# A change to a kernel

A Trainium2 kernel in raw Bass. Each change is traced through the code before it is run; then its result is given, and at the end why.

## The inputs

From the reference program:

~~~python
kernel_name = 'mk_perceiver_d1_seqx_r8_2a6f53'
~~~

The reference program's inputs, by name, type and shape:

~~~text
x: float32 [32, 64, 256]
ctx_2048: float32 [32, 1601, 256]
mask_BxS2_bk0: bool [32, 1601]
L0_attn_in_proj_w: float32 [1344, 256]
L0_attn_conv_w: float32 [768, 1, 4]
L0_attn_conv_b: float32 [768]
L0_attn_dt_bias: float32 [64]
L0_attn_A_log: float32 [64]
L0_attn_D: float32 [64]
L0_attn_norm_w: float32 [512]
L0_attn_out_proj_w: float32 [256, 512]
L0_ffn_gate_weight: float32 [32, 256]
L0_ffn_gate_up_proj: float32 [32, 192, 256]
L0_ffn_down_proj: float32 [32, 256, 96]
~~~

## The kernel

This version passes the check below. Parts that the changes do not touch are left out, as marked.

~~~python
from contextlib import ExitStack
import concourse.bass as bass
from concourse import mybir
F32 = mybir.dt.float32
I32 = mybir.dt.int32
U32 = mybir.dt.uint32
U8 = mybir.dt.uint8
ALU = mybir.AluOpType
ACT = mybir.ActivationFunctionType
AX = mybir.AxisListType
P = 128
D = 256
# ... lines 13 to 15 left out
TILES = TOK // P
TB = P // SEQ
CHUNKS = -(-CTX // P)
LAST = CHUNKS - 1
LAST_ROWS = CTX - LAST * P
INTER, STATE, HEADS, HD, TAPS = 512, 128, 64, 8, 4
CONV = INTER + 2 * STATE
CB = CONV // P
IB = INTER // P
PROJ = INTER + CONV + HEADS
LEVELS = (32, 16, 8, 4, 2, 1)
NL = len(LEVELS)
EXPERTS, TOP, EI, KEEP = 32, 8, 96, 0.8
GE = 4
GROUPS = EXPERTS // GE
# ... lines 31 to 34 left out
def build(nc, x, ctx, ctx_t, mask_t, w_in, conv_w, conv_b, dt_bias, a_log, skip_d, norm_w, w_out,
          w_router, w_gu, w_down, c_ident, c_sum, c_mask, c_expert, out):
    with ExitStack() as stack:
        def sb(name, shape, dt=F32):
# ... lines 39 to 44 stand in the diff
        level_sum = sb("level_sum", [P, NL, P])
        level_mask = sb("level_mask", [P, NL, P])
# ... lines 47 to 51 left out
        conv_w_sb = sb("conv_w_sb", [P, CB, TAPS])
        conv_b_sb = sb("conv_b_sb", [P, CB])
# ... lines 54 to 111 left out
        flags_ready = sem("flags_ready")
        ln1_step = sem("ln1_step")
# ... lines 114 to 151 stand in the diff
                sp.dma_start(x_all[:], x.rearrange("(t p) d -> p t d", p=P)).then_inc(x_loaded, 16)
                sp.wait_ge(mask_cleared, 1)
                sp.dma_start(mask_u8[:, 0:LAST, :],
                             mask_t[0:LAST * P, :].rearrange("(c p) b -> p c b", p=P)).then_inc(mask_loaded, 16)
                sp.dma_start(mask_u8[0:LAST_ROWS, LAST, :], mask_t[LAST * P:CTX, :]).then_inc(mask_loaded, 16)
                sp.wait_ge(flags_ready, 1)
                sp.wait_ge(ones_col, 1)
                with sp.Fori(0, TILES // 2) as j:
                    for p in range(2):
                        t = j * 2 + p
                        def load(c):
                            n = P if c < LAST else LAST_ROWS
                            sp.dma_start(ctx_t_sb[p][c][:, :, :, 0:n],
                                         ctx_t[t].rearrange("b (k p) m -> p b k m", p=P)[:, :, :, c * P:c * P + n]
                                         ).then_inc(ctx_loaded[p], 16)
# ... lines 167 to 173 stand in the diff
                                load(c)
            @block.gpsimd
            def _(pool):
                pool.memset(mask_u8[:], 0).then_inc(mask_cleared, 1)
                pool.memset(ones[:], 1.0).then_inc(ones_set, 1)
                pool.memset(minus_half[:], -0.5).then_inc(half_set, 1)
                for p in range(2):
                    for c in range(CHUNKS):
                        last = pool.memset(ctx_sb[p][c][:, :, D:D + 1], 1.0)
                last.then_inc(ones_col, 1)
                pool.wait_ge(half_set, 1)
# ... lines 185 to 193 stand in the diff
                dve.wait_ge(mask_loaded, 32)
                dve.tensor_copy(mask_f[:], mask_u8[:].rearrange("p c b -> p (c b)")).then_inc(mask_ready, 1)
# ... lines 196 to 216 left out
                n_sub = dve.alloc_register("dve_chunks_shifted")
                dve.reg_mov(n_max, 0)
# ... lines 219 to 233 stand in the diff
                                out=col_max[0:n, cols], in0=ps_s[c][0:n, cols],
                                scalar=mask_bias[0:n, c, bass.ds(t * TB + b, 1)], in1=col_max[0:n, cols],
# ... lines 236 to 253 stand in the diff
                            cols = slice(b * SEQ, (b + 1) * SEQ)
                            last = dve.scalar_tensor_tensor(
# ... lines 256 to 258 left out
                        last.then_inc(shifted, 1)
                    shift(LAST)
# ... lines 261 to 285 stand in the diff
                act.dma_start(ident[:], c_ident).then_inc(const_loaded, 16)
                act.dma_start(level_sum[:], c_sum).then_inc(const_loaded, 16)
                act.dma_start(level_mask[:], c_mask).then_inc(const_loaded, 16)
                act.dma_start(expert_no[:], c_expert).then_inc(const_loaded, 16)
                act.dma_start(w_in_sb[:], w_in.rearrange("(k p) n -> p k n", p=P)).then_inc(const_loaded, 16)
                act.dma_start(w_out_sb[:], w_out.rearrange("(k p) n -> p k n", p=P)).then_inc(const_loaded, 16)
                act.dma_start(w_router_sb[:], w_router.rearrange("(k p) n -> p k n", p=P)).then_inc(const_loaded, 16)
                act.dma_start(conv_w_sb[:], conv_w.rearrange("(k p) n -> p k n", p=P)).then_inc(const_loaded, 16)
                act.dma_start(conv_b_sb[:], conv_b).then_inc(const_loaded, 16)
                act.dma_start(dt_bias_sb[:], dt_bias).then_inc(const_loaded, 16)
                act.dma_start(neg_a[:], a_log).then_inc(const_loaded, 16)
                act.dma_start(half_d[:], skip_d).then_inc(const_loaded, 16)
                act.dma_start(norm_sb[:], norm_w).then_inc(const_loaded, 16)
                n_exp = act.alloc_register("act_chunks_exped")
                act.reg_mov(n_exp, 0)
# ... lines 301 to 315 stand in the diff
                    exponent(LAST)
# ... lines 317 to 323 stand in the diff
                pe.wait_ge(mask_ready, 1)
                pe.wait_ge(ones_set, 1)
                pe.matmul(ps_count, ones[:, 0:1], mask_f[:], start=True, stop=True).then_inc(counted, 1)
                pe.matmul(ps_fence, ones[:], ones[:, 0:2], start=True, stop=True).then_inc(gathered, 1)
                pe.wait_ge(const_loaded, 13 * 16)
                n_s = pe.alloc_register("pe_chunks_scored")
                n_pv = pe.alloc_register("pe_chunks_summed")
                n_ld = [pe.alloc_register(f"pe_chunks_loaded{p}") for p in range(2)]
                for r in (n_s, n_pv, *n_ld):
                    pe.reg_mov(r, 0)
                total = TILES * CHUNKS
                pe.wait_ge(flags_ready, 1)
# ... lines 336 to 342 stand in the diff
                        pe.reg_add(n_ld[p], n_ld[p], 1)
                        for c in range(LAST):
# ... lines 345 to 351 stand in the diff
                                for k in range(KD):
                                    pe.matmul(ps_s[c][0:n, b * SEQ:(b + 1) * SEQ],
# ... lines 354 to 356 left out
                            pe.reg_add(n_s, n_s, 1)
                        score(LAST)
                        for c in range(LAST):
# ... lines 360 to 373 stand in the diff
                                                 ctx_sb[p][c][0:n, b, :], start=(c == LAST), stop=(c == LAST),
                                                 skip_group_check=True)
                            pe.reg_add(n_pv, n_pv, 1)
                            return last
                        gather(LAST)
                        for c in range(LAST):
# ... lines 380 to 390 stand in the diff
                        last.then_inc(dt_projected, 1)
        phase.close()
        w_gu_sb = sb("w_gu_sb", [P, KD, EXPERTS, 2 * EI])
        w_down_sb = sb("w_down_sb", [P, GROUPS * HB, D])
# ... lines 395 to 406 left out
        conv = tmp("conv", [P, CB, P])
        conv_tanh = tmp("conv_tanh", [P, CB, P])
        act2 = tmp("act2", [P, CB, P])
        decay = tmp("decay", [P, NL, HEADS])
        g_masked = tmp("g_masked", [P, NL, P])
# ... lines 412 to 415 left out
        xdec = tmp("xdec", [P, NL - 1, INTER])
# ... lines 417 to 452 left out
        ps_decay = bank[4][:, 0:NL * HEADS].rearrange("p (j h) -> p j h", h=HEADS)
# ... lines 454 to 458 left out
            return ps_conv[m // 4][:, m % 4, :]
        def by_head(a):
# ... lines 461 to 507 stand in the diff
                for n, e in enumerate(range(0, EXPERTS, 8)):
                    sp.dma_start(w_gu_sb[:, :, e:e + 8, :],
                                 w_gu.rearrange("(k p) e f -> p k e f", p=P)[:, :, e:e + 8, :]).then_inc(gu_loaded, 16)
                sp.dma_start(w_down_sb[:], w_down.rearrange("(n p) d -> p n d", p=P)).then_inc(down_loaded, 16)
            @block.scalar
            def _(act):
                act.activation(neg_a[:], neg_a[:], ACT.Exp).then_inc(a_exp, 1)
                act.activation(step_abs[:], dt_flat, ACT.Abs).then_inc(z_abs, 1)
                act.wait_ge(z_abs, 1)
                act.activation(step_exp[:], step_abs[:], ACT.Exp, scale=-1.0).then_inc(z_exp, 1)
# ... lines 518 to 560 stand in the diff
                dve.wait_ge(z_log, 1)
                dve.scalar_tensor_tensor(out=dt_flat, in0=dt_flat, scalar=0.0, in1=step_log[:],
# ... lines 563 to 575 left out
                                      ).then_inc(step_done, 1)
                dve.wait_ge(step_done, 6 + IB)
# ... lines 578 to 655 stand in the diff
                    then(dve.max(top[:], r_prob[:]))
                    waited(dve)
# ... lines 658 to 675 left out
                    assert steps[0] == ROUTER_STEPS
            @block.tensor
# ... lines 678 to 731 stand in the diff
        phase.close()
        phase = stack.enter_context(ExitStack())
# ... lines 734 to 737 left out
        ht = tmp("ht", [P, 2, GW])
        ps_gate_e = [bank[0][:, 0:GW], bank[1][:, 0:GW]]
# ... lines 740 to 782 stand in the diff
                                           ALU.mult).then_inc(weighted, 1)
            @block.vector
# ... lines 785 to 796 stand in the diff
                pe.wait_ge(gu_loaded, 64)
                pe.wait_ge(down_loaded, 16)
# ... lines 799 to 807 stand in the diff
                                                 w_gu_sb[:, k, g * GE:(g + 1) * GE, f:f + EI],
# ... lines 809 to 823 stand in the diff
                        last.then_inc(summed if g == GROUPS - 1 else downed, 1)
                    for g in range(GROUPS + 2):
                        if g < GROUPS:
                            project(g)
                        if g >= 2:
# ... lines 829 to 834 stand in the diff
def level_constants():
    import numpy as np
    at = np.arange(P)
    total = np.zeros((P, NL, P), np.float32)
    mask = np.zeros((P, NL, P), np.float32)
    for j, half in enumerate(LEVELS):
        block = at // (2 * half)
        second = at % (2 * half) >= half
        middle = block * 2 * half + half - 1
        k, tok = at[:, None], at[None, :]
        same = block[:, None] == block[None, :]
        after = same & second[None, :] & (k > middle[None, :]) & (k <= tok)
        before = same & ~second[None, :] & (k > tok) & (k <= middle[None, :])
        total[:, j, :] = after | before
        mask[:, j, :] = 0.25 * (same & ~second[:, None] & second[None, :])
    return total, mask
def kernel(x, ctx_2048, mask_BxS2_bk0, L0_attn_in_proj_w, L0_attn_conv_w, L0_attn_conv_b, L0_attn_dt_bias,
# ... lines 852 to 857 left out
    total, mask = level_constants()
    ctx = a(ctx_2048).reshape(TILES, TB, CTX, D)
    arrays = {
# ... lines 861 to 865 left out
        "conv_w": a(L0_attn_conv_w).reshape(CONV, TAPS),
        "conv_b": a(L0_attn_conv_b).reshape(CB, P).T,
# ... lines 868 to 876 left out
        "c_sum": total,
# ... lines 878 to 888 left out
~~~

## The check

Each version is built for the chip and then run in the instruction-level simulator with its race detector on. The run must end, and the outputs must be finite and agree with the reference within bounds. A version can fail by a data race, a semaphore race, a deadlock, NaN or inf, wrong values, a read of memory that it has not written, or a refusal by the build. The simulator fills memory that was never written with NaN and refuses most reads of bytes that still belong to an earlier tile.

## Change 1, to the kernel above

~~~diff
--- before.py
+++ after.py
@@ -39,6 +39,14 @@
             return stack.enter_context(nc.sbuf_tensor(name, shape, dt))
         def sem(name):
             return stack.enter_context(nc.semaphore(name))
+        fresh = []
+        def loop_sem(name):
+            fresh.append(sem(name))
+            return fresh[-1]
+        def start_loop_sems(eng):
+            for s in fresh:
+                eng.sem_inc(s, 1)
+            fresh.clear()
         bank = [stack.enter_context(nc.psum_tensor(f"bank{n}", [P, 512], F32)) for n in range(8)]
         ident = sb("ident", [P, P])
         ones = sb("ones", [P, P])
@@ -114,38 +122,42 @@
         ln1_rstd = sem("ln1_rstd")
         ones_col = sem("ones_col")
         ctx_loaded = [sem("ctx_loaded0"), sem("ctx_loaded1")]
-        gathered = sem("gathered")
-        q_normed = sem("q_normed")
-        q_turned = sem("q_turned")
-        q_ready = sem("q_ready")
-        scored = sem("scored")
-        max_cleared = sem("max_cleared")
-        chunk_maxed = sem("chunk_maxed")
-        max_turned = sem("max_turned")
-        q_maxed = sem("q_maxed")
-        diag_ready = sem("diag_ready")
-        rows_ready = sem("rows_ready")
-        rows_copied = sem("rows_copied")
-        shifted = sem("shifted")
-        exped = sem("exped")
-        denom_ready = sem("denom_ready")
-        weight_ready = sem("weight_ready")
-        x2_ready = sem("x2_ready")
-        ln2_stats = sem("ln2_stats")
-        ln2_moments = sem("ln2_moments")
-        ln2_var = sem("ln2_var")
-        ln2_rstd = sem("ln2_rstd")
-        ln2_normed = sem("ln2_normed")
-        ln2_turned = sem("ln2_turned")
-        ln2_ready = sem("ln2_ready")
-        xt_kept = sem("xt_kept")
-        dt_projected = sem("dt_projected")
+        gathered = loop_sem("gathered")
+        q_normed = loop_sem("q_normed")
+        q_turned = loop_sem("q_turned")
+        q_ready = loop_sem("q_ready")
+        scored = loop_sem("scored")
+        max_cleared = loop_sem("max_cleared")
+        chunk_maxed = loop_sem("chunk_maxed")
+        max_turned = loop_sem("max_turned")
+        q_maxed = loop_sem("q_maxed")
+        diag_ready = loop_sem("diag_ready")
+        rows_ready = loop_sem("rows_ready")
+        rows_copied = loop_sem("rows_copied")
+        shifted = loop_sem("shifted")
+        exped = loop_sem("exped")
+        denom_ready = loop_sem("denom_ready")
+        weight_ready = loop_sem("weight_ready")
+        x2_ready = loop_sem("x2_ready")
+        ln2_stats = loop_sem("ln2_stats")
+        ln2_moments = loop_sem("ln2_moments")
+        ln2_var = loop_sem("ln2_var")
+        ln2_rstd = loop_sem("ln2_rstd")
+        ln2_normed = loop_sem("ln2_normed")
+        ln2_turned = loop_sem("ln2_turned")
+        ln2_ready = loop_sem("ln2_ready")
+        xt_kept = loop_sem("xt_kept")
+        dt_projected = loop_sem("dt_projected")
         dt_biased = sem("dt_biased")
         def active(eng, c, t):
             return eng.value_load(flags[0:1, bass.ds(t + c * TILES, 1)], min_val=0, max_val=1)
         wait_taken = sem("wait_taken")
         def waited(eng):
             eng.sem_inc(wait_taken, 1)
+        with nc.Block() as block:
+            @block.sync
+            def _(sp):
+                start_loop_sems(sp)
         with nc.Block() as block:
             @block.sync
             def _(sp):
@@ -167,7 +179,7 @@
                             sp.dma_start(ctx_sb[p][c][0:n, :, 0:D],
                                          ctx[t, :, c * P:c * P + n, :].rearrange("b m d -> m b d")
                                          ).then_inc(ctx_loaded[p], 16)
-                        sp.wait_ge(gathered, t)
+                        sp.wait_ge(gathered, after(t))
                         load(LAST)
                         for c in range(LAST):
                             with sp.If(active(sp, c, t) > 0):
@@ -185,9 +197,9 @@
                 pool.wait_ge(ln1_step, 3)
                 pool.tensor_tensor(rstd1[:], var1[:], minus_half[:], ALU.pow).then_inc(ln1_rstd, 1)
                 with pool.Fori(0, TILES) as t:
-                    pool.wait_ge(ln2_var, t + 1)
+                    pool.wait_ge(ln2_var, after(t + 1))
                     pool.tensor_tensor(rstd[:], var_eps[:], minus_half[:, 0:1], ALU.pow).then_inc(ln2_rstd, 1)
-                    pool.wait_ge(ln2_ready, t + 1)
+                    pool.wait_ge(ln2_ready, after(t + 1))
                     pool.tensor_copy(xt_all[:, t, :], xt[:].rearrange("p k m -> p (k m)")).then_inc(xt_kept, 1)
             @block.vector
             def _(dve):
@@ -219,15 +231,15 @@
                 dve.reg_mov(n_sub, 0)
                 total = TILES * CHUNKS
                 with dve.Fori(0, TILES) as t:
-                    dve.wait_ge(q_turned, t)
+                    dve.wait_ge(q_turned, after(t))
                     dve.tensor_scalar(xn[:], x_all[:, t, :], moments1[:, t, 0:1], rstd1[:, bass.ds(t, 1)],
                                       ALU.subtract, ALU.mult).then_inc(q_normed, 1)
                     dve.memset(col_max[:], -MASKED).then_inc(max_cleared, 1)
-                    dve.wait_ge(max_cleared, t + 1)
+                    dve.wait_ge(max_cleared, after(t + 1))
                     def take_max(c):
                         n = P if c < LAST else LAST_ROWS
                         v = dve.snap(n_max, min_val=0, max_val=total)
-                        dve.wait_ge(chunk_maxed, v)
+                        dve.wait_ge(chunk_maxed, after(v))
                         for b in range(TB):
                             cols = slice(b * SEQ, (b + 1) * SEQ)
                             last = dve.scalar_tensor_tensor(
@@ -236,18 +248,18 @@
                                 op0=ALU.add, op1=ALU.max)
                         last.then_inc(chunk_maxed, 1)
                         dve.reg_add(n_max, n_max, 1)
-                    dve.wait_ge(scored, t + 1)
+                    dve.wait_ge(scored, after(t + 1))
                     waited(dve)
                     take_max(LAST)
                     for c in range(LAST):
                         with dve.If(active(dve, c, t) > 0):
                             take_max(c)
-                    dve.wait_ge(max_turned, t + 1)
+                    dve.wait_ge(max_turned, after(t + 1))
                     dve.tensor_reduce(q_max[:], ps_max, AX.X, ALU.max).then_inc(q_maxed, 1)
-                    dve.wait_ge(q_maxed, t + 1)
+                    dve.wait_ge(q_maxed, after(t + 1))
                     dve.tensor_scalar(max_diag[:], ident[:], q_max[:, 0:1], None, ALU.mult).then_inc(diag_ready, 1)
                     dve.tensor_scalar(valid[:], q_max[:], -0.5 * MASKED, None, ALU.is_gt)
-                    dve.wait_ge(rows_copied, t + 1)
+                    dve.wait_ge(rows_copied, after(t + 1))
                     def shift(c):
                         n = P if c < LAST else LAST_ROWS
                         for b in range(TB):
@@ -261,25 +273,25 @@
                     for c in range(LAST):
                         with dve.If(active(dve, c, t) > 0):
                             shift(c)
-                    dve.wait_ge(gathered, t + 2)
+                    dve.wait_ge(gathered, after(t + 2))
                     dve.reciprocal(denom[:], ps_o[:, D:D + 1]).then_inc(denom_ready, 1)
-                    dve.wait_ge(denom_ready, t + 1)
+                    dve.wait_ge(denom_ready, after(t + 1))
                     dve.tensor_tensor(weight[:], denom[:], valid[:], ALU.mult).then_inc(weight_ready, 1)
-                    dve.wait_ge(weight_ready, t + 1)
+                    dve.wait_ge(weight_ready, after(t + 1))
                     dve.scalar_tensor_tensor(out=x_all[:, t, :], in0=ps_o[:, 0:D], scalar=weight[:, 0:1],
                                              in1=x_all[:, t, :], op0=ALU.mult, op1=ALU.add).then_inc(x2_ready, 1)
-                    dve.wait_ge(x2_ready, t + 1)
+                    dve.wait_ge(x2_ready, after(t + 1))
                     waited(dve)
                     dve.bn_stats(stats[:], x_all[:, t, :]).then_inc(ln2_stats, 1)
-                    dve.wait_ge(ln2_stats, t + 1)
+                    dve.wait_ge(ln2_stats, after(t + 1))
                     waited(dve)
                     dve.bn_aggr(moments[:], stats[:]).then_inc(ln2_moments, 1)
-                    dve.wait_ge(ln2_moments, t + 1)
+                    dve.wait_ge(ln2_moments, after(t + 1))
                     dve.tensor_scalar(var_eps[:], moments[:, 1:2], EPS, None, ALU.add).then_inc(ln2_var, 1)
-                    dve.wait_ge(ln2_rstd, t + 1)
+                    dve.wait_ge(ln2_rstd, after(t + 1))
                     dve.tensor_scalar(xn[:], x_all[:, t, :], moments[:, 0:1], rstd[:, 0:1],
                                       ALU.subtract, ALU.mult).then_inc(ln2_normed, 1)
-                    dve.wait_ge(dt_projected, t + 1)
+                    dve.wait_ge(dt_projected, after(t + 1))
                     dve.tensor_tensor(dt_all[:, t, :], ps_dt, dt_bias_sb[:], ALU.add).then_inc(dt_biased, 1)
             @block.scalar
             def _(act):
@@ -301,15 +313,15 @@
                 total = TILES * CHUNKS
                 act.wait_ge(flags_ready, 1)
                 with act.Fori(0, TILES) as t:
-                    act.wait_ge(q_turned, t + 1)
-                    act.wait_ge(xt_kept, t)
+                    act.wait_ge(q_turned, after(t + 1))
+                    act.wait_ge(xt_kept, after(t))
                     act.copy(xt[:], ps_qt).then_inc(q_ready, 1)
-                    act.wait_ge(rows_ready, t + 1)
+                    act.wait_ge(rows_ready, after(t + 1))
                     act.copy(max_rows[:], ps_rows).then_inc(rows_copied, 1)
                     def exponent(c):
                         n = P if c < LAST else LAST_ROWS
                         v = act.snap(n_exp, min_val=0, max_val=total)
-                        act.wait_ge(shifted, v + 1)
+                        act.wait_ge(shifted, after(v + 1))
                         act.activation(probs[0:n, c, :], probs[0:n, c, :], ACT.Exp, scale=D ** -0.5
                                        ).then_inc(exped, 1)
                         act.reg_add(n_exp, n_exp, 1)
@@ -317,7 +329,7 @@
                     for c in range(LAST):
                         with act.If(active(act, c, t) > 0):
                             exponent(c)
-                    act.wait_ge(ln2_turned, t + 1)
+                    act.wait_ge(ln2_turned, after(t + 1))
                     act.copy(xt[:], ps_xt).then_inc(ln2_ready, 1)
             @block.tensor
             def _(pe):
@@ -336,7 +348,7 @@
                 with pe.Fori(0, TILES // 2) as j:
                     for p in range(2):
                         t = j * 2 + p
-                        pe.wait_ge(q_normed, t + 1)
+                        pe.wait_ge(q_normed, after(t + 1))
                         for k in range(KD):
                             last = pe.transpose(ps_qt[:, k, :], xn[:, k * P:(k + 1) * P], ident[:])
                         last.then_inc(q_turned, 1)
@@ -345,7 +357,7 @@
                             f = active(pe, c, t)
                             pe.reg_add(n_ld[p], n_ld[p], f)
                         pe.wait_ge(ctx_loaded[p], pe.snap(n_ld[p], min_val=0, max_val=total) * 32)
-                        pe.wait_ge(q_ready, t + 1)
+                        pe.wait_ge(q_ready, after(t + 1))
                         def score(c):
                             n = P if c < LAST else LAST_ROWS
                             for b in range(TB):
@@ -360,14 +372,14 @@
                             with pe.If(active(pe, c, t) > 0):
                                 score(c)
                         pe.matmul(ps_fence, ones[:], ones[:, 0:2], start=True, stop=True).then_inc(scored, 1)
-                        pe.wait_ge(chunk_maxed, pe.snap(n_s, min_val=0, max_val=total))
+                        pe.wait_ge(chunk_maxed, after(pe.snap(n_s, min_val=0, max_val=total)))
                         pe.transpose(ps_max, col_max[:], ident[:]).then_inc(max_turned, 1)
-                        pe.wait_ge(diag_ready, t + 1)
+                        pe.wait_ge(diag_ready, after(t + 1))
                         pe.matmul(ps_rows, ones[:], max_diag[:], start=True, stop=True).then_inc(rows_ready, 1)
                         def gather(c):
                             n = P if c < LAST else LAST_ROWS
                             v = pe.snap(n_pv, min_val=0, max_val=total)
-                            pe.wait_ge(exped, v + 1)
+                            pe.wait_ge(exped, after(v + 1))
                             for b in range(TB):
                                 last = pe.matmul(ps_o[b * SEQ:(b + 1) * SEQ, 0:D + 1],
                                                  probs[0:n, c, b * SEQ:(b + 1) * SEQ],
@@ -380,11 +392,11 @@
                             with pe.If(active(pe, c, t) > 0):
                                 gather(c)
                         pe.matmul(ps_fence, ones[:], ones[:, 0:2], start=True, stop=True).then_inc(gathered, 1)
-                        pe.wait_ge(ln2_normed, t + 1)
+                        pe.wait_ge(ln2_normed, after(t + 1))
                         for k in range(KD):
                             last = pe.transpose(ps_xt[:, k, :], xn[:, k * P:(k + 1) * P], ident[:])
                         last.then_inc(ln2_turned, 1)
-                        pe.wait_ge(ln2_ready, t + 1)
+                        pe.wait_ge(ln2_ready, after(t + 1))
                         for k in range(KD):
                             last = pe.matmul(ps_dt, xt[:, k, :], w_in_sb[:, k, PROJ - HEADS:PROJ],
                                              start=(k == 0), stop=(k == KD - 1))
@@ -461,47 +473,51 @@
             return a.rearrange("p (h e) -> p h e", e=HD)
         def spread(a):
             return a.unsqueeze(2).broadcast_to([P, HEADS, HD])
-        xs_ready = sem("xs_ready")
-        conv_projected = sem("conv_projected")
-        gate_projected = sem("gate_projected")
-        conv_first = sem("conv_first")
-        conv_step = sem("conv_step")
-        conv_tanhed = sem("conv_tanhed")
-        conv_acted = sem("conv_acted")
-        decay_summed = sem("decay_summed")
-        decay_ready = sem("decay_ready")
-        g_ready = sem("g_ready")
-        x_turned = sem("x_turned")
-        g_split = sem("g_split")
-        g_diaged = sem("g_diaged")
-        own_ready = sem("own_ready")
-        xdt_ready = sem("xdt_ready")
-        xdec_ready = sem("xdec_ready")
-        flowed = sem("flowed")
-        flow_scaled = sem("flow_scaled")
-        y_added = sem("y_added")
-        gate_tanhed = sem("gate_tanhed")
-        gate_acted = sem("gate_acted")
-        y_gated_ready = sem("y_gated_ready")
-        y_summed = sem("y_summed")
-        y_var_ready = sem("y_var_ready")
-        y_pow_ready = sem("y_pow_ready")
-        y_rstd_ready = sem("y_rstd_ready")
-        y_turned = sem("y_turned")
-        yt_ready = sem("yt_ready")
-        mixed = sem("mixed")
-        x3_ready = sem("x3_ready")
-        ln3_stats = sem("ln3_stats")
-        ln3_moments = sem("ln3_moments")
-        ln3_var = sem("ln3_var")
-        ln3_rstd = sem("ln3_rstd")
-        ln3_normed = sem("ln3_normed")
-        ln3_turned = sem("ln3_turned")
-        xr_ready = sem("xr_ready")
+        xs_ready = loop_sem("xs_ready")
+        conv_projected = loop_sem("conv_projected")
+        gate_projected = loop_sem("gate_projected")
+        conv_first = loop_sem("conv_first")
+        conv_step = loop_sem("conv_step")
+        conv_tanhed = loop_sem("conv_tanhed")
+        conv_acted = loop_sem("conv_acted")
+        decay_summed = loop_sem("decay_summed")
+        decay_ready = loop_sem("decay_ready")
+        g_ready = loop_sem("g_ready")
+        x_turned = loop_sem("x_turned")
+        g_split = loop_sem("g_split")
+        g_diaged = loop_sem("g_diaged")
+        own_ready = loop_sem("own_ready")
+        xdt_ready = loop_sem("xdt_ready")
+        xdec_ready = loop_sem("xdec_ready")
+        flowed = loop_sem("flowed")
+        flow_scaled = loop_sem("flow_scaled")
+        y_added = loop_sem("y_added")
+        gate_tanhed = loop_sem("gate_tanhed")
+        gate_acted = loop_sem("gate_acted")
+        y_gated_ready = loop_sem("y_gated_ready")
+        y_summed = loop_sem("y_summed")
+        y_var_ready = loop_sem("y_var_ready")
+        y_pow_ready = loop_sem("y_pow_ready")
+        y_rstd_ready = loop_sem("y_rstd_ready")
+        y_turned = loop_sem("y_turned")
+        yt_ready = loop_sem("yt_ready")
+        mixed = loop_sem("mixed")
+        x3_ready = loop_sem("x3_ready")
+        ln3_stats = loop_sem("ln3_stats")
+        ln3_moments = loop_sem("ln3_moments")
+        ln3_var = loop_sem("ln3_var")
+        ln3_rstd = loop_sem("ln3_rstd")
+        ln3_normed = loop_sem("ln3_normed")
+        ln3_turned = loop_sem("ln3_turned")
+        xr_ready = loop_sem("xr_ready")
         xr_kept = sem("xr_kept")
-        routed = sem("routed")
-        router_step = sem("router_step")
-        r_exped = sem("r_exped")
+        routed = loop_sem("routed")
+        router_step = loop_sem("router_step")
+        r_exped = loop_sem("r_exped")
+        with nc.Block() as block:
+            @block.sync
+            def _(sp):
+                start_loop_sems(sp)
         with nc.Block() as block:
             @block.sync
             def _(sp):
@@ -518,43 +534,43 @@
                 act.wait_ge(z_exp, 1)
                 act.activation(step_log[:], step_exp[:], ACT.Ln, bias=1.0).then_inc(z_log, 1)
                 with act.Fori(0, TILES) as t:
-                    act.wait_ge(gate_projected, t)
+                    act.wait_ge(gate_projected, after(t))
                     waited(act)
                     act.copy(xs[:].rearrange("p k m -> p (k m)"), xt_all[:, t, :]).then_inc(xs_ready, 1)
-                    act.wait_ge(conv_projected, t + 1)
-                    act.wait_ge(conv_acted, t)
+                    act.wait_ge(conv_projected, after(t + 1))
+                    act.wait_ge(conv_acted, after(t))
                     for m in CONV_ORDER:
                         act.activation(conv[:, m, :], ps_conv_block(m), ACT.Identity, bias=conv_b_sb[:, m:m + 1],
                                        scale=conv_w_sb[:, m, TAPS - 1:TAPS]).then_inc(conv_first, 1)
-                    act.wait_ge(decay_summed, t + 1)
+                    act.wait_ge(decay_summed, after(t + 1))
                     act.activation(decay[:], ps_decay, ACT.Exp).then_inc(decay_ready, 1)
-                    act.wait_ge(conv_step, (t + 1) * (TAPS - 1) * CB)
+                    act.wait_ge(conv_step, after((t + 1) * (TAPS - 1) * CB))
                     act.activation(conv_tanh[:], conv[:], ACT.Tanh, scale=0.5).then_inc(conv_tanhed, 1)
-                    act.wait_ge(gate_projected, t + 1)
+                    act.wait_ge(gate_projected, after(t + 1))
                     act.activation(gate_tanh[:], ps_gate[:], ACT.Tanh, scale=0.5).then_inc(gate_tanhed, 1)
-                    act.wait_ge(y_gated_ready, t + 1)
+                    act.wait_ge(y_gated_ready, after(t + 1))
                     act.activation(y_square[:], y_gated[:], ACT.Square, accum_out=y_sum[:]).then_inc(y_summed, 1)
-                    act.wait_ge(y_turned, t + 1)
+                    act.wait_ge(y_turned, after(t + 1))
                     act.copy(yt[:], ps_yt).then_inc(yt_ready, 1)
-                    act.wait_ge(ln3_turned, t + 1)
+                    act.wait_ge(ln3_turned, after(t + 1))
                     act.copy(xr[:], ps_x3).then_inc(xr_ready, 1)
-                    act.wait_ge(xr_ready, t + 1)
+                    act.wait_ge(xr_ready, after(t + 1))
                     waited(act)
                     act.copy(xt_all[:, t, :], xr[:].rearrange("p k m -> p (k m)")).then_inc(xr_kept, 1)
-                    act.wait_ge(router_step, t * ROUTER_STEPS + 1)
+                    act.wait_ge(router_step, after(t * ROUTER_STEPS + 1))
                     act.activation(r_exp[:], ps_logit, ACT.Exp, bias=r_max[:, 0:1], accum_out=r_sum[:]
                                    ).then_inc(r_exped, 1)
             @block.gpsimd
             def _(pool):
                 with pool.Fori(0, TILES) as t:
-                    pool.wait_ge(decay_ready, t + 1)
-                    pool.wait_ge(xdt_ready, t + 1)
+                    pool.wait_ge(decay_ready, after(t + 1))
+                    pool.wait_ge(xdt_ready, after(t + 1))
                     for j in range(NL - 1):
                         pool.tensor_tensor(by_head(xdec[:, j, :]), by_head(xdt[:]), spread(decay[:, j, :]),
                                            ALU.mult).then_inc(xdec_ready, 1)
-                    pool.wait_ge(y_var_ready, t + 1)
+                    pool.wait_ge(y_var_ready, after(t + 1))
                     pool.tensor_tensor(y_pow[:], y_var[:], minus_half[:, 0:1], ALU.pow).then_inc(y_pow_ready, 1)
-                    pool.wait_ge(ln3_var, t + 1)
+                    pool.wait_ge(ln3_var, after(t + 1))
                     pool.tensor_tensor(rstd[:], var_eps[:], minus_half[:, 0:1], ALU.pow).then_inc(ln3_rstd, 1)
             @block.vector
             def _(dve):
@@ -578,78 +594,78 @@
                 with dve.Fori(0, TILES) as t:
                     for n, (k, m) in enumerate(CONV_STEPS):
                             if k == 1:
-                                dve.wait_ge(conv_first, t * CB + (2 if m in CONV_ORDER[:2] else CB))
+                                dve.wait_ge(conv_first, after(t * CB + (2 if m in CONV_ORDER[:2] else CB)))
                             else:
-                                dve.wait_ge(conv_step, t * len(CONV_STEPS) + CONV_STEPS.index((k - 1, m)) + 1)
+                                dve.wait_ge(conv_step, after(t * len(CONV_STEPS) + CONV_STEPS.index((k - 1, m)) + 1))
                             now = conv[:, m, :].rearrange("p (b s) -> p b s", b=TB)[:, :, k:]
                             dve.scalar_tensor_tensor(
                                 out=now, in0=ps_conv_block(m).rearrange("p (b s) -> p b s", b=TB)[:, :, 0:SEQ - k],
                                 scalar=conv_w_sb[:, m, TAPS - 1 - k:TAPS - k], in1=now,
                                 op0=ALU.mult, op1=ALU.add).then_inc(conv_step, 1)
-                    dve.wait_ge(conv_tanhed, t + 1)
+                    dve.wait_ge(conv_tanhed, after(t + 1))
                     dve.scalar_tensor_tensor(out=act2[:].rearrange("p m t -> p (m t)"),
                                              in0=conv_tanh[:].rearrange("p m t -> p (m t)"), scalar=1.0,
                                              in1=conv[:].rearrange("p m t -> p (m t)"), op0=ALU.add, op1=ALU.mult
                                              ).then_inc(conv_acted, 1)
-                    dve.wait_ge(gate_tanhed, t + 1)
+                    dve.wait_ge(gate_tanhed, after(t + 1))
                     dve.scalar_tensor_tensor(out=gate2[:], in0=gate_tanh[:], scalar=1.0, in1=ps_gate[:],
                                              op0=ALU.add, op1=ALU.mult).then_inc(gate_acted, 1)
-                    dve.wait_ge(x_turned, t + 1)
-                    dve.wait_ge(xdec_ready, t * (NL - 1))
+                    dve.wait_ge(x_turned, after(t + 1))
+                    dve.wait_ge(xdec_ready, after(t * (NL - 1)))
                     dve.tensor_tensor(by_head(xdt[:]), by_head(ps_x[:]), spread(dt_all[:, t, :]), ALU.mult
                                       ).then_inc(xdt_ready, 1)
-                    dve.wait_ge(g_ready, t + 1)
+                    dve.wait_ge(g_ready, after(t + 1))
                     dve.tensor_tensor(g_masked[:], ps_g.unsqueeze(1).broadcast_to([P, NL, P]), level_mask[:],
                                       ALU.mult).then_inc(g_split, 1)
                     dve.tensor_tensor_reduce(out=g_scrap[:], in0=ps_g, in1=ident[:], scale=0.25, scalar=0.0,
                                              op0=ALU.mult, op1=ALU.add, accum_out=g_diag[:]).then_inc(g_diaged, 1)
-                    dve.wait_ge(g_diaged, t + 1)
+                    dve.wait_ge(g_diaged, after(t + 1))
                     dve.scalar_tensor_tensor(out=own[:], in0=dt_all[:, t, :], scalar=g_diag[:, 0:1], in1=half_d[:],
                                              op0=ALU.mult, op1=ALU.add).then_inc(own_ready, 1)
-                    dve.wait_ge(own_ready, t + 1)
+                    dve.wait_ge(own_ready, after(t + 1))
                     dve.tensor_tensor(by_head(y[:]), by_head(ps_x[:]), spread(own[:]), ALU.mult
                                       ).then_inc(y_added, 1)
                     for n in range(NL):
                         j = NL - 1 - n
-                        dve.wait_ge(flowed, t * NL + n + 1)
+                        dve.wait_ge(flowed, after(t * NL + n + 1))
                         if n == 0:
-                            dve.wait_ge(decay_ready, t + 1)
+                            dve.wait_ge(decay_ready, after(t + 1))
                         dve.tensor_tensor(by_head(flow[:, n % 2, :]), by_head(ps_flow[n % 2][:]),
                                           spread(decay[:, j, :]), ALU.mult).then_inc(flow_scaled, 1)
-                        dve.wait_ge(flow_scaled, t * NL + n + 1)
-                        dve.wait_ge(y_added, t * (NL + 1) + n + 1)
+                        dve.wait_ge(flow_scaled, after(t * NL + n + 1))
+                        dve.wait_ge(y_added, after(t * (NL + 1) + n + 1))
                         dve.tensor_tensor(y[:], y[:], flow[:, n % 2, :], ALU.add).then_inc(y_added, 1)
-                    dve.wait_ge(gate_acted, t + 1)
-                    dve.wait_ge(y_added, (t + 1) * (NL + 1))
+                    dve.wait_ge(gate_acted, after(t + 1))
+                    dve.wait_ge(y_added, after((t + 1) * (NL + 1)))
                     dve.tensor_tensor(y_gated[:], y[:], gate2[:], ALU.mult).then_inc(y_gated_ready, 1)
-                    dve.wait_ge(y_summed, t + 1)
+                    dve.wait_ge(y_summed, after(t + 1))
                     dve.tensor_scalar(y_var[:], y_sum[:], 0.25 / INTER, EPS, ALU.mult, ALU.add
                                       ).then_inc(y_var_ready, 1)
-                    dve.wait_ge(y_pow_ready, t + 1)
+                    dve.wait_ge(y_pow_ready, after(t + 1))
                     dve.tensor_scalar(y_rstd[:], y_pow[:], 0.5, None, ALU.mult).then_inc(y_rstd_ready, 1)
-                    dve.wait_ge(y_rstd_ready, t + 1)
-                    dve.wait_ge(mixed, t + 1)
+                    dve.wait_ge(y_rstd_ready, after(t + 1))
+                    dve.wait_ge(mixed, after(t + 1))
                     dve.scalar_tensor_tensor(out=x_all[:, t, :], in0=ps_mix, scalar=y_rstd[:, 0:1],
                                              in1=x_all[:, t, :], op0=ALU.mult, op1=ALU.add).then_inc(x3_ready, 1)
-                    dve.wait_ge(x3_ready, t + 1)
+                    dve.wait_ge(x3_ready, after(t + 1))
                     waited(dve)
                     dve.bn_stats(stats[:], x_all[:, t, :]).then_inc(ln3_stats, 1)
-                    dve.wait_ge(ln3_stats, t + 1)
+                    dve.wait_ge(ln3_stats, after(t + 1))
                     waited(dve)
                     dve.bn_aggr(moments[:], stats[:]).then_inc(ln3_moments, 1)
-                    dve.wait_ge(ln3_moments, t + 1)
+                    dve.wait_ge(ln3_moments, after(t + 1))
                     dve.tensor_scalar(var_eps[:], moments[:, 1:2], EPS, None, ALU.add).then_inc(ln3_var, 1)
-                    dve.wait_ge(ln3_rstd, t + 1)
+                    dve.wait_ge(ln3_rstd, after(t + 1))
                     dve.tensor_scalar(xn[:], x_all[:, t, :], moments[:, 0:1], rstd[:, 0:1],
                                       ALU.subtract, ALU.mult).then_inc(ln3_normed, 1)
                     steps = [0]
                     def then(instruction):
                         steps[0] += 1
                         instruction.then_inc(router_step, 1)
-                        dve.wait_ge(router_step, t * ROUTER_STEPS + steps[0])
-                    dve.wait_ge(routed, t + 1)
+                        dve.wait_ge(router_step, after(t * ROUTER_STEPS + steps[0]))
+                    dve.wait_ge(routed, after(t + 1))
                     then(dve.tensor_reduce(r_max[:], ps_logit, AX.X, ALU.max, negate=True))
-                    dve.wait_ge(r_exped, t + 1)
+                    dve.wait_ge(r_exped, after(t + 1))
                     then(dve.reciprocal(r_inv[:], r_sum[:]))
                     then(dve.tensor_scalar(r_prob[:], r_exp[:], r_inv[:, 0:1], None, ALU.mult))
                     waited(dve)
@@ -678,54 +694,54 @@
             def _(pe):
                 pe.wait_ge(step_done, 6 + IB)
                 with pe.Fori(0, TILES) as t:
-                    pe.wait_ge(xs_ready, t + 1)
-                    pe.wait_ge(conv_step, t * (TAPS - 1) * CB)
-                    pe.wait_ge(r_exped, t)
+                    pe.wait_ge(xs_ready, after(t + 1))
+                    pe.wait_ge(conv_step, after(t * (TAPS - 1) * CB))
+                    pe.wait_ge(r_exped, after(t))
                     for m in range(CB):
                         for k in range(KD):
                             last = pe.matmul(ps_conv_block(m), w_in_sb[:, k, INTER + m * P:INTER + (m + 1) * P],
                                              xs[:, k, :], start=(k == 0), stop=(k == KD - 1))
                     last.then_inc(conv_projected, 1)
-                    pe.wait_ge(gate_acted, t)
+                    pe.wait_ge(gate_acted, after(t))
                     for k in range(KD):
                         last = pe.matmul(ps_gate[:], xs[:, k, :], w_in_sb[:, k, 0:INTER],
                                          start=(k == 0), stop=(k == KD - 1))
                     last.then_inc(gate_projected, 1)
-                    pe.wait_ge(yt_ready, t)
+                    pe.wait_ge(yt_ready, after(t))
                     for j in range(NL):
                         last = pe.matmul(ps_decay[:, j, :], level_sum[:, j, :], adt_all[:, t, :],
                                          start=True, stop=True)
                     last.then_inc(decay_summed, 1)
-                    pe.wait_ge(conv_acted, t + 1)
-                    pe.wait_ge(y_added, t * (NL + 1))
+                    pe.wait_ge(conv_acted, after(t + 1))
+                    pe.wait_ge(y_added, after(t * (NL + 1)))
                     for m in range(IB):
                         last = pe.transpose(ps_x[:, m * P:(m + 1) * P], act2[:, m, :], ident[:])
                     last.then_inc(x_turned, 1)
                     pe.matmul(ps_g, act2[:, IB, :], act2[:, IB + 1, :], start=True, stop=True).then_inc(g_ready, 1)
-                    pe.wait_ge(g_split, t + 1)
+                    pe.wait_ge(g_split, after(t + 1))
                     for n in range(NL):
                         j = NL - 1 - n
                         if n == 0:
-                            pe.wait_ge(xdt_ready, t + 1)
+                            pe.wait_ge(xdt_ready, after(t + 1))
                         else:
-                            pe.wait_ge(xdec_ready, t * (NL - 1) + j + 1)
+                            pe.wait_ge(xdec_ready, after(t * (NL - 1) + j + 1))
                         if n >= 2:
-                            pe.wait_ge(flow_scaled, t * NL + n - 1)
+                            pe.wait_ge(flow_scaled, after(t * NL + n - 1))
                         pe.matmul(ps_flow[n % 2][:], g_masked[:, j, :], xdt[:] if n == 0 else xdec[:, j, :],
                                   start=True, stop=True).then_inc(flowed, 1)
-                    pe.wait_ge(y_gated_ready, t + 1)
+                    pe.wait_ge(y_gated_ready, after(t + 1))
                     for m in range(IB):
                         last = pe.transpose(ps_yt[:, m, :], y_gated[:, m * P:(m + 1) * P], ident[:])
                     last.then_inc(y_turned, 1)
-                    pe.wait_ge(yt_ready, t + 1)
+                    pe.wait_ge(yt_ready, after(t + 1))
                     for m in range(IB):
                         last = pe.matmul(ps_mix, yt[:, m, :], w_out_sb[:, m, :], start=(m == 0), stop=(m == IB - 1))
                     last.then_inc(mixed, 1)
-                    pe.wait_ge(ln3_normed, t + 1)
+                    pe.wait_ge(ln3_normed, after(t + 1))
                     for k in range(KD):
                         last = pe.transpose(ps_x3[:, k, :], xn[:, k * P:(k + 1) * P], ident[:])
                     last.then_inc(ln3_turned, 1)
-                    pe.wait_ge(xr_ready, t + 1)
+                    pe.wait_ge(xr_ready, after(t + 1))
                     for k in range(KD):
                         last = pe.matmul(ps_logit, xr[:, k, :], w_router_sb[:, k, :], start=(k == 0), stop=(k == KD - 1))
                     last.then_inc(routed, 1)
@@ -740,43 +756,47 @@
         ps_up_e = [bank[2][:, 0:GW], bank[3][:, 0:GW]]
         ps_ht = [bank[4][:, 0:GW], bank[5][:, 0:GW]]
         ps_y = bank[6][:, 0:D]
-        xe_ready = sem("xe_ready")
-        gu_projected = sem("gu_projected")
-        gate_silued = sem("gate_silued")
-        up_gated = sem("up_gated")
-        weighted = sem("weighted")
-        h_turned = sem("h_turned")
-        ht_ready = sem("ht_ready")
+        xe_ready = loop_sem("xe_ready")
+        gu_projected = loop_sem("gu_projected")
+        gate_silued = loop_sem("gate_silued")
+        up_gated = loop_sem("up_gated")
+        weighted = loop_sem("weighted")
+        h_turned = loop_sem("h_turned")
+        ht_ready = loop_sem("ht_ready")
         downed = sem("downed")
-        summed = sem("summed")
-        added = sem("added")
+        summed = loop_sem("summed")
+        added = loop_sem("added")
         stored = sem("stored")
+        with nc.Block() as block:
+            @block.sync
+            def _(sp):
+                start_loop_sems(sp)
         with nc.Block() as block:
             @block.sync
             def _(sp):
                 out_v = out.rearrange("(t p) d -> t p d", p=P)
                 with sp.Fori(0, TILES) as t:
-                    sp.wait_ge(added, t + 1)
+                    sp.wait_ge(added, after(t + 1))
                     sp.dma_start(out_v[t], x_all[:, t, :]).then_inc(stored, 16)
                 sp.wait_ge(stored, TILES * 16)
             @block.scalar
             def _(act):
                 with act.Fori(0, TILES) as t:
-                    act.wait_ge(gu_projected, t * GROUPS)
+                    act.wait_ge(gu_projected, after(t * GROUPS))
                     waited(act)
                     act.copy(xe[:].rearrange("p k m -> p (k m)"), xt_all[:, t, :]).then_inc(xe_ready, 1)
                     for g in range(GROUPS + 1):
                         if g < GROUPS:
-                            act.wait_ge(gu_projected, t * GROUPS + g + 1)
+                            act.wait_ge(gu_projected, after(t * GROUPS + g + 1))
                             act.activation(gate[:, g % 2, :], ps_gate_e[g % 2], ACT.Silu).then_inc(gate_silued, 1)
                         if g >= 1:
-                            act.wait_ge(h_turned, t * GROUPS + g)
+                            act.wait_ge(h_turned, after(t * GROUPS + g))
                             act.copy(ht[:, (g - 1) % 2, :], ps_ht[(g - 1) % 2]).then_inc(ht_ready, 1)
             @block.gpsimd
             def _(pool):
                 with pool.Fori(0, TILES) as t:
                     for g in range(GROUPS):
-                        pool.wait_ge(up_gated, t * GROUPS + g + 1)
+                        pool.wait_ge(up_gated, after(t * GROUPS + g + 1))
                         pool.tensor_tensor(hidden[:, g % 2, :].rearrange("p (e f) -> p e f", e=GE),
                                            up_gate[:, g % 2, :].rearrange("p (e f) -> p e f", e=GE),
                                            comb_all[:, t, g * GE:(g + 1) * GE].unsqueeze(2).broadcast_to([P, GE, EI]),
@@ -785,12 +805,12 @@
             def _(dve):
                 with dve.Fori(0, TILES) as t:
                     for g in range(GROUPS):
-                        dve.wait_ge(gate_silued, t * GROUPS + g + 1)
+                        dve.wait_ge(gate_silued, after(t * GROUPS + g + 1))
                         if g >= 2:
-                            dve.wait_ge(weighted, t * GROUPS + g - 1)
+                            dve.wait_ge(weighted, after(t * GROUPS + g - 1))
                         dve.tensor_tensor(up_gate[:, g % 2, :], gate[:, g % 2, :], ps_up_e[g % 2], ALU.mult
                                           ).then_inc(up_gated, 1)
-                    dve.wait_ge(summed, t + 1)
+                    dve.wait_ge(summed, after(t + 1))
                     dve.tensor_tensor(x_all[:, t, :], ps_y, x_all[:, t, :], ALU.add).then_inc(added, 1)
             @block.tensor
             def _(pe):
@@ -799,9 +819,9 @@
                 with pe.Fori(0, TILES) as t:
                     def project(g):
                         if g == 0:
-                            pe.wait_ge(xe_ready, t + 1)
+                            pe.wait_ge(xe_ready, after(t + 1))
                         if g >= 2:
-                            pe.wait_ge(up_gated, t * GROUPS + g - 1)
+                            pe.wait_ge(up_gated, after(t * GROUPS + g - 1))
                         for ps, f in ((ps_gate_e, 0), (ps_up_e, EI)):
                             for k in range(KD):
                                 last = pe.matmul(ps[g % 2].rearrange("p (e f) -> p e f", e=GE), xe[:, k, :],
@@ -809,15 +829,15 @@
                                                  start=(k == 0), stop=(k == KD - 1))
                         last.then_inc(gu_projected, 1)
                     def turn(g):
-                        pe.wait_ge(weighted, t * GROUPS + g + 1)
+                        pe.wait_ge(weighted, after(t * GROUPS + g + 1))
                         for m in range(HB):
                             last = pe.transpose(ps_ht[g % 2][:, m * P:(m + 1) * P],
                                                 hidden[:, g % 2, m * P:(m + 1) * P], ident[:])
                         last.then_inc(h_turned, 1)
                     def down(g):
                         if g == 0:
-                            pe.wait_ge(added, t)
-                        pe.wait_ge(ht_ready, t * GROUPS + g + 1)
+                            pe.wait_ge(added, after(t))
+                        pe.wait_ge(ht_ready, after(t * GROUPS + g + 1))
                         for m in range(HB):
                             last = pe.matmul(ps_y, ht[:, g % 2, m * P:(m + 1) * P], w_down_sb[:, g * HB + m, :],
                                              start=(g == 0 and m == 0), stop=(g == GROUPS - 1 and m == HB - 1))
@@ -829,6 +849,8 @@
                             down(g - 2)
                         if 1 <= g <= GROUPS:
                             turn(g - 1)
+def after(n):
+    return n + 1
 ROUTER_STEPS = 19
 CONV_ORDER = (4, 5, 0, 1, 2, 3)
 CONV_STEPS = [(k, m) for part in (CONV_ORDER[:2], CONV_ORDER[2:]) for k in range(1, TAPS) for m in part]
~~~

### Trace

1. The diff, hunk by hunk.
 - Lines 39-44: adds the list `fresh`, `loop_sem` (allocates and records a semaphore) and `start_loop_sems` (adds 1 to each recorded semaphore, then clears the list).
 - Lines 114-151: 26 phase-one semaphores, `gathered` to `dt_projected`, become loop semaphores. `dt_biased`, `wait_taken`, `ctx_loaded` and `ones_col` do not. A sync-only block is added.
 - Sync, Pool, Vector, Scalar and Tensor loops of phase one: thresholds become `after(...)`.
 - Lines 461-507: phase-two semaphores become loop semaphores, except `xr_kept`. Another sync-only block is added.
 - Phase-two loops: the same threshold change.
 - Lines 740-782: phase-three semaphores become loop semaphores, except `downed` and `stored`. Another sync-only block is added.
 - Phase-three loops: the same threshold change.
 - Module level: `def after(n): return n + 1`.
 No buffer, bank, shape or operand changes.

2. Is every recorded semaphore raised exactly once? Phase one's names are created before its new block, whose body calls `start_loop_sems(sp)`, and `fresh.clear()` follows. Phase two's names are created after that, so the second call raises only those. Phase three behaves the same way. No semaphore gets 2 and none created through `loop_sem` gets 0. If the decorated body is traced at block exit instead of at once, the list content is still the same, since no `loop_sem` call lies between.

3. Is the name `after` sound? It is defined below `build` at module level, like `ROUTER_STEPS`, and both are looked up when `build` runs. `level_constants` assigns a local `after`, but that binding belongs to that function and no wait is made there. `fresh` is mutated, never rebound, so the closures need no declaration.

4. Can an engine of the main block run before SP's increments? The increments sit in an earlier `nc.Block()`. Phase two gives a comparison: `act.activation(step_abs[:], dt_flat, ACT.Abs)` comes with no printed wait on phase one's `dve.tensor_tensor(dt_all[:, t, :], ...).then_inc(dt_biased, 1)`, and `dt_biased` has no printed waiter at all. The later block must therefore be separated from the earlier one. The suspicion that a block with only a sync body is separated less strongly remains: the Trainium skill does not say how a block ends. Even so, an SP increment that arrived late would only delay waits, because every threshold rose by exactly 1 and the sum of increments is what counts; a lead of one cannot appear. The possible harm would be a detector report, not a wrong order.

5. Phase one, `gathered`. Before the loop PE does `pe.matmul(ps_fence, ...).then_inc(gathered, 1)`, so the old value is 1 before tile 0 and the new one is 2. SP at t=0 waits 1, already met by the start; at t=1 it waits 2, met by the pre-loop fence; at t=2 it waits 3, met by tile 0's fence, which is the release of buffer p=0. Vector at t=0 waits `after(2)` = 3, tile 0's fence. At the last t the wait is TILES+2 of the final value TILES+2. Each wait is met by the same instruction as before.

6. The counters held in registers. `v = dve.snap(n_max, ...)` starts at 0: `after(v)` = 1, met at the start, as 0 was. After one chunk v=1 and the wait is 2. Scalar's `after(v + 1)` on `shifted` is 2 for the first chunk: start plus one. PE's `after(pe.snap(n_s, ...))` waits for all chunks scored so far, plus 1. PE's `exped` wait is `after(v + 1)`, also shifted. In contrast `ctx_loaded[p]` keeps `* 32`, and it is a plain `sem` starting at 0: two loads of 16 each per chunk. This pairs correctly.

7. Remaining phase-one waits: `q_turned` (Vector `after(t)`, Scalar `after(t + 1)`), `q_normed`, `max_cleared`, `scored`, `max_turned`, `q_maxed`, `diag_ready`, `rows_ready`, `rows_copied`, `xt_kept`, `denom_ready`, `weight_ready`, `x2_ready`, the `ln2_*` waits, `q_ready`, `dt_projected`. Each printed use carries `after`. PE at j=0, p=1 has t=1 and waits `q_normed` at 3: start plus two normalisations. Printed waits without it (`mask_cleared`, `flags_ready`, `ones_col`, `half_set`, `ln1_step`, `mask_loaded`, `mask_ready`, `ones_set`, `const_loaded`) are on plain semaphores.

8. Does a stray unshifted wait hide in phase two? `conv_first` at t=0 with m=4 needs 2 first-taps: `after(2)` = 3. `conv_step` at t=0, k=2 waits `after(index + 1)`. Scalar waits `after((t + 1) * (TAPS - 1) * CB)`, with CB = (512+256)/128 = 6: 18 steps, threshold 19, and `CONV_STEPS` has 3*6 = 18 entries. PE at t=1 waits `after(18)`. `router_step` inside `then` is `after(t * ROUTER_STEPS + steps[0])`: the first threshold is 2, and Scalar waits `after(t * 19 + 1)` = 2 on the same first reduction. `xdec_ready` for n=1 has j=4: `after(5)` = 6 after five Pool products. `flow_scaled` for n=2 is `after(1)` = 2. `y_added` ends at 7 per tile: `after(7)` = 8. `step_done`, `z_abs`, `z_exp` and `z_log` are plain with plain thresholds.

9. Phase three: `gu_projected` at t=0 is `after(0)` = 1, met at the start, then `after(g + 1)`. `weighted` for Vector at g=2 is `after(1)` = 2. `added` for PE at t=0 is 1; at t=1 it is 2, met by the first add. `summed` is loop-started and Vector waits `after(t + 1)`; the increment `last.then_inc(summed if g == GROUPS - 1 else downed, 1)` keeps one per tile. `downed` has no printed waiter. `stored` is plain and `TILES * 16` remains exact for SP's DMAs.

10. Could two increments now meet one wait? Each loop semaphore still has one producing engine in its block. SP's only contribution precedes that block and is a constant, so thresholds name a unique producer increment. Reuse of `bank` and tiles relies on unchanged orderings.

11. Cost in resources: no additional semaphore is made, since `loop_sem` calls `sem`, and no SBUF is added. `sem_inc` on SP is the same call as in `waited`, and the Trainium skill notes that sequencer instructions are not completion signals for engine work; here no engine work is being signalled, only a constant.

12. Lines 196-216 and 658-675 are left out, so a wait on a loop semaphore there cannot be checked.

13. Weighing: the riskiest new access is SP's initial increment against first-trip waits such as `sp.wait_ge(gathered, after(t))`, closed by the separate earlier `with nc.Block()` and by a uniform shift at every printed wait. No printed line yields a deadlock or a premature wait. The forecast is a pass, with residual doubt on the left-out lines and on how a one-engine block ends.

Verdict before the run: it passes the check (chance of passing: 88 in 100).

### Result

The version passed the check.

## Why change 1 passed

A near version failed with a semaphore race:

~~~text
SemaphoreRace: Activation (I-4181) increments semaphore 192:gate_silued from 2 to 3 and is not ordered after DVE (I-4327)'s wait for it >= 2, which can be met by SP (I-4125) (incremented it to 1) and also by this update: on hardware the wait may pass after either.
~~~

From that version to this one:

~~~diff
--- before.py
+++ after.py
@@ -159,4 +159,7 @@
             def _(sp):
                 start_loop_sems(sp)
+        with nc.Block() as block:
+            @block.sync
+            def _(sp):
                 sp.dma_start(x_all[:], x.rearrange("(t p) d -> p t d", p=P)).then_inc(x_loaded, 16)
                 sp.wait_ge(mask_cleared, 1)
@@ -516,4 +519,7 @@
             def _(sp):
                 start_loop_sems(sp)
+        with nc.Block() as block:
+            @block.sync
+            def _(sp):
                 for n, e in enumerate(range(0, EXPERTS, 8)):
                     sp.dma_start(w_gu_sb[:, :, e:e + 8, :],
@@ -766,4 +772,7 @@
             def _(sp):
                 start_loop_sems(sp)
+        with nc.Block() as block:
+            @block.sync
+            def _(sp):
                 out_v = out.rearrange("(t p) d -> t p d", p=P)
                 with sp.Fori(0, TILES) as t:
~~~

The riskiest place is the constant start of 1: SP raises every loop semaphore, while the loops wait for thresholds that assume it is already there. What keeps it right is that `start_loop_sems(sp)` stands in a `with nc.Block()` of its own, and a second `with nc.Block()` opens before the loops.

The near version lacks that second opening, so SP's increments run in the block of the loops. DVE's wait for `gate_silued` >= 2 is likely `dve.wait_ge(gate_silued, after(t * GROUPS + g + 1))` at t=0, g=0. It should be met by SP's 1 plus Activation's first `.then_inc(gate_silued, 1)`. With nothing ordering SP before it, Activation's first two increments could also reach 2. The message says this: Activation's update from 2 to 3 is not ordered after the wait, which "can be met by SP (I-4125)" and "also by this update".

The deciding rule comes from the message: one wait must not be open to different increments. That the block end orders SP's increments before the loops follows from the two runs. Apart from that, every printed threshold on a loop semaphore rose by the same 1, so each wait names the same producer increment as before. By the code, a late start would only make waits stricter; what the near version does on a chip is not run.

The trace in hindsight. The forecast was right. Step 4 decided it: it located SP's increments in the earlier block, took block separation from phase two's unwaited read of `dt_flat`, and saw that without it the harm would be "a detector report, not a wrong order". The near run reports exactly such a race. Steps 5 to 9 close the other risk, a threshold left unshifted; their sums recount.

The pass settles the doubt in steps 4 and 13 about a sync-only block: the checker takes its end as ordering SP's increments before the next block. It also settles, for this check, step 12's doubt about the left-out lines. Step 4's separation was an inference from printed lines.

To carry over. When semaphores get a start value from one engine and all waits are shifted by it, check that every increment a wait does not count is ordered after that wait or after the increments it counts, the start increments included (putting these in an earlier block orders them first), and that each threshold shifts by the same amount.
